# A change to a kernel

A Trainium2 kernel in raw Bass. Each change is traced through the code before it is run; then its result is given, and at the end why.

## The inputs

From the reference program:

~~~python
kernel_name = 'mk_adj_ffn_d1_adj_r2_6eced2'
~~~

The reference program's inputs, by name, type and shape:

~~~text
x: float32 [2048, 512]
adj: float32 [2048, 2048]
L0_ffn_shared_w1: float32 [1024, 512]
L0_ffn_shared_w2: float32 [512, 1024]
L0_ffn_expert_w1: float32 [8, 1024, 512]
L0_ffn_expert_w2: float32 [8, 512, 1024]
L0_ffn_router_w: float32 [8, 512]
L0_ffn_ln_gamma: float32 [512]
L0_ffn_ln_beta: float32 [512]
~~~

## The kernel

This version passes the check below. Parts that the changes do not touch are left out, as marked.

~~~python
from contextlib import ExitStack
import concourse.bass as bass
from concourse import mybir
ALU = mybir.AluOpType
ACT = mybir.ActivationFunctionType
F32 = mybir.dt.float32
F16 = mybir.dt.float16
BF16 = mybir.dt.bfloat16
I32 = mybir.dt.int32
I16 = mybir.dt.int16
AX_X = mybir.AxisListType.X
ds = bass.ds
P = 128
N = 2048
D = 512
F = 1024
E = 8
UNITS = E + 1
NT = N // P
DB = D // P
FB = F // P
EPS = 1e-5
# ... lines 23 to 27 left out
UNROLL = 4
# ... lines 29 to 41 left out
ROUTED_TILES = N // P + E - 1
TILES = NT + ROUTED_TILES
BASE_W = D + 1
RING = 6
AHEAD = RING - 1
PAD = N
ROUTE_TILE = 12
def build(nc, x, adj, adj_t, w1, w2, router_t, gamma, beta, out):
    with ExitStack() as ctx:
        def sb(name, shape, dt):
            return ctx.enter_context(nc.sbuf_tensor(name, shape, dt))
        def sem(name):
            return ctx.enter_context(nc.semaphore(name))
# ... lines 55 to 62 left out
        HALF = REST // 2
# ... lines 64 to 91 left out
        ht = [zf[:, r * D:(r + 1) * D].bitcast(F16) for r in range(4)] + [work[:, 10240:11264], work[:, 11264:12288]]
        xg_z = raw[:, :, :].rearrange("p b (t d) -> p (b t) d", d=D)
        SLOTS = 4
        gb = sb("gb", [P, 2, D], F32)
        xb = sb("xb", [P, 2, D], F32)
        raw_early = [xb[:, :, :].rearrange("p b d -> p (b d)"), raw[:, 0, :], raw[:, 1, :]]
        hb = sb("hb", [P, 2, 2 * D], F16)
        part = [work[:, 0:2 * HALF], work[:, 2 * HALF:4 * HALF], hb[:, 0, :], hb[:, 1, :]]
        part = [v.rearrange("p (h n) -> p h n", h=2) for v in part]
# ... lines 101 to 110 left out
        stb = sb("stb", [P, 2, 6], F32)
        mvb = sb("mvb", [P, 2, 2], F32)
        rb = sb("rb", [P, 2, 2], F32)
        power = sb("power", [P, UNROLL], F32)
# ... lines 115 to 123 left out
        rt = sb("rt", [P, DB, E], F32)
        r3 = sb("r3", [P, DB, 3, E], BF16)
# ... lines 126 to 135 left out
        lg = late([NT, E])
        mx = late([NT])
        ex = late([NT, E])
        se = late([NT])
        gate = late([NT])
        key = late([NT, E])
        top = late([NT])
        hot16 = late([NT + 1, E], F16)
        ahead_of = late([E, E])
        til = late([3, E])
        tili = late([2, E], I32)
        sel = late([NT, E])
        rr = late([2, NT], F16)
        ri = late([3, NT], I32)
        past = late([ROUTED_TILES, E])[0:1, :, :]
        lst = late([ROUTED_TILES], I32)
        tacc = late([ROUTED_TILES])[0:1, :]
        rtr = s2t.rearrange("p (d e) -> p d e", e=E)
        assert taken[0] <= 2 * NT * D // 2
        zero_row = xb[:, :, :].rearrange("p b d -> p (b d)")[:, 0:BASE_W]
# ... lines 156 to 161 left out
        assert taken[0] <= 7 * D
        first_of = sb("first_of", [P, E], F32)
        before = sb("before", [P, E, E], F32)
        unit = sb("unit", [1, TILES], I32)
        bank = [ctx.enter_context(nc.psum_tensor(f"bank{i}", [P, 512], F32)) for i in range(8)]
        acc = [bank[i][:, :] for i in range(8)]
        pst = [bank[6][:, :].bitcast(F16), bank[7][:, :].bitcast(F16)]
        pst16 = [bank[6][:, :].bitcast(I16), bank[7][:, :].bitcast(I16)]
# ... lines 170 to 175 stand in the diff
        x_in = [sem("x_in0"), sem("x_in1")]
        small_in = sem("small_in")
        a_loaded = [sem(f"a_loaded{i}") for i in range(4)]
        t_loaded = [sem(f"t_loaded{i}") for i in range(2)]
        consts = sem("consts")
        const0 = sem("const0")
        tri_ok = sem("tri_ok")
        xh_seq = sem("xh_seq")
# ... lines 184 to 217 left out
        tr_ok = sem("tr_ok")
        turned = sem("turned")
        wt_ok = sem("wt_ok")
        xg_in = sem("xg_in")
        xz_in = [sem("xz_in0"), sem("xz_in1")]
        x1_ok = sem("x1_ok")
        x1_stored = sem("x1_stored")
        ln_seq = sem("ln_seq")
# ... lines 226 to 232 stand in the diff
        h_stored = [sem("h_stored0"), sem("h_stored1")]
        dinvz_ok = sem("dinvz_ok")
        s2_stored = [sem("s2_stored_early"), sem("s2_stored_shared"), sem("s2_stored_late")]
        pads_stored = sem("pads_stored")
        ht_in = [sem(f"ht_in{i}") for i in range(RING)]
        s2_in = [sem("s2_in0"), sem("s2_in1")]
        base_in = [sem("base_in0"), sem("base_in1")]
# ... lines 240 to 251 left out
        r_ok = sem("r_ok")
        l_seq = sem("l_seq")
        l_ok = sem("l_ok")
# ... lines 255 to 265 left out
        dve_waits = sem("dve_waits")
# ... lines 267 to 287 left out
        def early(rnd, s):
            if isinstance(rnd, int) and rnd < 2:
# ... lines 290 to 298 left out
        def by_dma(q):
            return isinstance(q, int) and q < EARLY_CHUNKS and q % 2 == 1
        def turn_count(q):
            return q // 2 + 1 if isinstance(q, int) and q < EARLY_CHUNKS else q + 1 - EARLY_CHUNKS // 2
        def turn_bank(q, b):
            return q // 2 % 2 if isinstance(q, int) and q < EARLY_CHUNKS else b
        def later(g, m, s):
# ... lines 306 to 308 left out
            if isinstance(m, int) and m == MIXED and s == STEPS - 2:
                return q, 2, EARLY0 - 1
            before = m <= MIXED if isinstance(m, int) else g == 0
# ... lines 312 to 314 left out
        def _(sp):
# ... lines 316 to 339 left out
            sp.dma_start(gb[:, 0, :], gamma.rearrange("(a d) -> a d", a=1).to_broadcast([P, D])).then_inc(small_in, 16)
            sp.dma_start(gb[:, 1, :], beta.rearrange("(a d) -> a d", a=1).to_broadcast([P, D])).then_inc(small_in, 16)
            sp.dma_start(rt[:, :, :], router_t.rearrange("(b p) e -> p b e", p=P)).then_inc(small_in, 16)
# ... lines 343 to 371 left out
            def macro(g, m, first):
                c0, nc_ = Y_GROUPS[g][0] * P, Y_GROUPS[g][1] * P
                for s in range(STEPS):
                    j = STEPS * (m - g * NT // STEPS) + s
                    if g == 2:
                        sp.wait_ge(atlo_ok, 2 * NT + j - 2 if j >= 3 else 2 * NT - (j == 0))
                    elif not (first and s < 2):
                        sp.wait_ge(atlo_ok, STEPS * m + s - 1)
                    sp.dma_start(at_end[:, j % 3, :] if g == 2 else at[:, s % 2, 0:nc_],
                                 adjt_j[ds(j, 1), :, c0:c0 + nc_].rearrange("a p n -> (a p) n")
                                 ).then_inc(at_end_loaded[j % 3] if g == 2 else at_loaded[s % 2], 16)
                    if isinstance(m, int) and m == 0 and s < 2:
                        turn(EARLY_CHUNKS - 3 + 2 * s)
                    if not (isinstance(m, int) and m == IDLE):
                        load_w(later(g, m - (g == 2), s), s % 2)
                if g == 0:
                    if first:
                        sp.wait_ge(z_acc, NT)
                    sp.dma_start(xg_r[:, ds(3 * m, 3), :], x_t[:, ds(3 * m, 3), :]).then_inc(xg_in, 16)
            sp.wait_ge(z_acc, Z_GROUPS[0][1])
            def columns_of(n):
                return ht[n % RING].rearrange("p (k t) -> p k t", t=P)
            def load_shared(n):
                if n >= RING:
                    sp.wait_ge(m1_ok, n - RING + 1)
                    sp.wait_ge(r_ok, n - RING + 1)
# ... lines 398 to 402 left out
                sp.dma_start(columns_of(n), h_dram[n * P:(n + 1) * P, :], transpose=True).then_inc(ht_in[n % RING], 16)
            def load_routed(n):
                sp.wait_ge(hrow_got[n % SLOTS], 16 * ((n - NT) // SLOTS) + 16)
                sp.wait_ge(m1_ok, n - RING + 1)
                sp.dma_start(columns_of(n), hslot[n % SLOTS], transpose=True).then_inc(ht_in[n % RING], 16)
            for g in range(2):
                m0 = g * NT // STEPS
                macro(g, m0, g == 0)
                with sp.Fori(m0 + 1, m0 + NT // STEPS) as m:
                    macro(g, m, False)
            for m in range(IDLE, MACROS - 1):
                macro(2, m, False)
            for n in range(2):
                load_shared(n)
            macro(2, MACROS - 1, False)
# ... lines 418 to 421 left out
            for n in range(2, RING):
# ... lines 423 to 428 left out
            for n in range(RING, NT):
# ... lines 430 to 447 left out
        def _(pool):
            def pool_wait(s, value):
                pool.wait_ge(s, value)
                pool.sem_inc(pool_waits, 1)
# ... lines 452 to 464 left out
            nc.gpsimd.memset(power[:, :], -0.5).then_inc(consts, 1)
            nc.gpsimd.affine_select(out=before[:, :, :], in_=before[:, :, :], compare_op=ALU.is_gt, fill=0.0, base=0,
                                    pattern=[[1, E], [-1, E]], channel_multiplier=0).then_inc(consts, 1)
            nc.gpsimd.iota(first_of[:, :], pattern=[[-1, E]], base=E, channel_multiplier=0,
                           allow_small_or_imprecise_dtypes=True).then_inc(consts, 1)
            pool.wait_ge(consts, 7)
            def x_root(batch):
                pool.wait_ge(xv_ok, batch + 1)
                nc.gpsimd.tensor_tensor(r4[:, 1, :], r4[:, 0, :], power[:, :], ALU.pow).then_inc(xr_ok, 1)
            def degree_root(j, b):
                pool.wait_ge(deg_ok, j + 1)
                nc.gpsimd.tensor_tensor(dv[:, b, 3:4], dv[:, b, 2:3], power[:, 0:1], ALU.pow).then_inc(deg_root, 1)
            def add_identity(j):
# ... lines 478 to 485 left out
                nc.gpsimd.tensor_tensor(square, square, ident2[:, :], ALU.add).then_inc(diag_ok, 1)
            degree_root(0, 0)
            add_identity(0)
            x_root(0)
            for i in range(NT // UNROLL - 1):
                for s in range(UNROLL):
                    degree_root(UNROLL * i + s + 1, (s + 1) % 2)
                    add_identity(UNROLL * i + s + 1)
                x_root(i + 1)
# ... lines 495 to 509 stand in the diff
                        pool.wait_ge(h_stored[b], slot_count(t + b, b))
                        nc.gpsimd.tensor_copy(hb[:, b, 0:D], xb[:, b, :]).then_inc(hhi_ok, 1)
                    pool.wait_ge(hhi_ok, t + b + 1)
                    nc.gpsimd.tensor_tensor(hb[:, b, D:2 * D], xb[:, b, :], hb[:, b, 0:D],
                                            ALU.subtract).then_inc(hlo_ok, 1)
                for b in range(2):
                    pool_wait(hlo_ok, t + b + 1)
# ... lines 517 to 523 stand in the diff
            for b in range(2):
                pool.wait_ge(h_stored[b], 16 * NT // 2)
            nc.gpsimd.memset(zero_row, 0.0).then_inc(zero_ok, 1)
            pool.wait_ge(zero_ok, 1)
            pool.dma_start(h_dram[N:N + P, :], zero_row[:, 0:D].bitcast(F16)).then_inc(pads_stored, 16)
            pool.dma_start(base_dram[N:N + P, :], zero_row).then_inc(pads_stored, 16)
            nc.gpsimd.iota(tile_no, pattern=[[1, ROUTED_TILES]], base=0, channel_multiplier=0,
                           allow_small_or_imprecise_dtypes=True).then_inc(route_consts, 1)
# ... lines 532 to 540 left out
            def gather_h(n):
                if n >= NT + SLOTS:
                    pool_wait(ht_in[(n - SLOTS) % RING], 16 * ((n - SLOTS) // RING) + 16)
# ... lines 544 to 569 left out
        def _(act):
# ... lines 571 to 586 left out
            def x_moment(batch, k):
# ... lines 588 to 591 left out
                if not (isinstance(batch, int) and batch == 1 and k == 0):
# ... lines 593 to 602 left out
            def stream_round(i, last):
                for s in range(UNROLL):
                    if not last:
                        for k in BEFORE.get(s, ()):
                            x_moment(i + 1, k)
                    high_s(UNROLL * i + s, s, isinstance(i, int) and i == 0 and s < 2)
                    high_u(i, s)
                    if not last:
# ... lines 611 to 614 left out
            def part_high(k):
# ... lines 616 to 623 left out
                nc.scalar.activation(part[k % 4][:, 0, :], kept[:, k // NT, k % NT, :], ACT.Copy,
# ... lines 625 to 631 left out
            def sums(chunk, b, src, first=False):
# ... lines 633 to 635 left out
                for a in range(2):
                    if not (isinstance(q, int) and q == 0 and a == 0):
                        act.wait_ge(abs_ok, 2 * q + a)
                    nc.scalar.activation(junk[:, :], src[:, a * D:(a + 1) * D], ACT.Abs,
# ... lines 640 to 672 left out
            def high(g, J, b, first=False):
                nc_ = Y_GROUPS[g][1] * P
                src, dst = at[:, b, 0:nc_], hl[:, b, 0, 0:nc_]
                if g == 2:
                    k = J - 2 * NT
                    src, dst = at_end[:, k % 3, :], hl_end[:, k % 3, 0, :]
# ... lines 679 to 684 left out
                nc.scalar.activation(dst, src, ACT.Copy, scale=A_SCALE).then_inc(athi_ok, 1)
            def macro(g, m, first, norm_t=None, x1_from=None):
                high_step = 0 if g < 2 or x1_from is not None else 1
                for s in range(STEPS):
                    b = s % 2
                    if not (first and s < 2) and (s != 1 or x1_from is None):
                        high(g, STEPS * m + s, b)
                    past = g == 2 and not (isinstance(m, int) and m == IDLE)
                    mm = m - past
                    if s >= LAG:
                        if not (isinstance(m, int) and m == IDLE):
                            store_w(later(g, mm, s - LAG), (s - LAG) % 2)
                    elif first and s:
                        store_w(early(ROUNDS - 1, s - LAG + early_count(ROUNDS - 1)), (s - LAG) % 2)
                    elif not (first or isinstance(m, int) and m == IDLE + 1):
                        store_w(later(g, mm - 1, s - LAG + STEPS), (s - LAG) % 2)
                    if not (isinstance(m, int) and m == IDLE):
                        act.wait_ge(raw_loaded[b], 32 * mm + 16 * (s // 2) + 16)
                        sums(later(g, mm, s), b, raw[:, b, :])
                    if norm_t is not None and s == high_step:
                        for e in range(2):
                            h_high(norm_t + e, e)
                    if s == 0 and x1_from is not None:
                        high(g, STEPS * m + 1, 1)
                        store_x1(g - 1, x1_from)
            def h_high(t, b):
                act.wait_ge(h_ok, t + 1)
                if not (isinstance(t, int) and t < 2):
                    act.wait_ge(h_stored[b], slot_count(t, b))
                nc.scalar.activation(hb[:, b, 0:D], xb[:, b, :], ACT.Copy).then_inc(hhi_ok, 1)
# ... lines 715 to 720 left out
            def store_s2(part, c0, c1, base):
                act.wait_ge(s2t_ok, part + 1)
                for k in range(4):
                    act.dma_start(s2_rows[k, c0:c1, :], s2t[32 * k + c0 - base:32 * k + c1 - base, :]
                                  ).then_inc(s2_stored[part], 16)
# ... lines 726 to 730 left out
            macro(0, 0, True)
            store_s2(0, EARLY0, CHUNKS, S2_FROM[0])
            with act.Fori(1, 4) as m:
                macro(0, m, False)
            macro(1, 4, False, x1_from=xg_r[:, 0:6, :])
            store_s2(1, 0, 4, S2_FROM[1])
            act.wait_ge(x1_stored, 48)
            macro(1, 5, False)
            with act.Fori(6, 8) as m:
                macro(1, m, False, 2 * m - 12)
            macro(2, 8, False, 4, x1_from=xg_r[:, 6:12, :])
            act.wait_ge(x1_stored, 96)
            macro(2, 9, False, 6)
            for m in range(10, MACROS):
                macro(2, m, False, 2 * m - 12)
# ... lines 746 to 748 left out
            nc.scalar.activation(junk[:, 0:1], power[:, 0:1], ACT.Silu)
            store_x1(2, xg_z)
            def tile(n, b, lead):
                for half in range(2):
                    act.wait_ge(pre_ok, 2 * n + half + 1)
                    if lead >= 1:
                        act.wait_ge(h1lo_ok, 2 * n + half - 1)
                    cols = slice(half * 512, half * 512 + 512)
                    nc.scalar.activation(h1[:, cols], pre[:, cols], ACT.Silu).then_inc(h1_ok, 1)
# ... lines 758 to 764 stand in the diff
            def shared_store(n, b):
                act.wait_ge(y_ok, n + 1)
                act.dma_start(base_dram[ds(n * P, P), 0:D], base_t[:, b, 0:D]).then_inc(y_stored[b], 16)
            def store_gate():
                act.wait_ge(gate_ok, 1)
                act.dma_start(base_dram[0:N, D:D + 1].rearrange("(t p) a -> p (t a)", p=P), gate,
                              allow_slow_non_contiguous=True).then_inc(gate_stored, 16)
# ... lines 772 to 775 left out
            def shared_tile(n, r):
                tile(n, r % 2, min(n, 2) if isinstance(n, int) else 2)
                if not (isinstance(n, int) and n < 2):
                    next_base(n, r % 2)
                if not (isinstance(n, int) and n == 0):
                    shared_store(n - 1, (r + 1) % 2)
            for n in range(2):
                shared_tile(n, n)
            store_s2(2, 4, EARLY0, S2_FROM[2])
            with act.Fori(1, ROUTE_TILE // 2) as i:
                for b in range(2):
                    shared_tile(2 * i + b, b)
            act.wait_ge(l_ok, NT + 1)
            nc.scalar.activation(ex[:, :, :], lg[:, :, :], ACT.Exp).then_inc(e_ok, 1)
            for n in range(ROUTE_TILE, NT):
                shared_tile(n, n % 2)
# ... lines 792 to 801 left out
        def _(dve):
            def chained(ins, s, value):
                ins.then_inc(s, 1)
                dve.wait_ge(s, value)
            dve.wait_ge(consts, 7)
            def x_stats(batch, s):
                t = UNROLL * batch + s
                chained(nc.vector.bn_stats(st4[:, s, :], xhat[:, ds(t, 1), :].rearrange("p a d -> p (a d)")),
                        xh_seq, XOPS * batch + 2 * s + 1)
                dve.sem_inc(dve_waits, 1)
                nc.vector.bn_aggr(mv4[:, s, :], st4[:, s, :]).then_inc(xh_seq, 1)
            def x_first():
                dve.wait_ge(xh_seq, XOPS)
                nc.vector.tensor_scalar(r4[:, 0, :], mv4[:, :, 1], EPS, None, ALU.add).then_inc(xv_ok, 1)
                chained(nc.vector.tensor_scalar(mv4[:, :, 0], mv4[:, :, 0], -1.0, None, ALU.mult), nm_ok, 1)
            def x_mean(batch):
                dve.wait_ge(xab_ok, 2 * UNROLL * batch - UNROLL)
                nc.vector.tensor_scalar(mv4[:, :, 0], xsum[:, 0, :], -1.0 / D, None, ALU.mult).then_inc(nm_ok, 1)
            def x_var(batch):
                dve.wait_ge(xab_ok, 2 * UNROLL * batch)
                nc.vector.tensor_scalar(r4[:, 0, :], xsum[:, 1, :], 1.0 / D, EPS, ALU.mult, ALU.add).then_inc(xv_ok, 1)
            def x_scales(batch, first):
# ... lines 824 to 827 left out
                nc.vector.tensor_scalar(r4[:, 2, :], r4[:, 1, :], U_SCALE, None, ALU.mult)
                nc.vector.scalar_tensor_tensor(out=r4[:, 3, :], in0=mv4[:, :, 0], scalar=U_SCALE, in1=r4[:, 1, :],
                                               op0=ALU.mult, op1=ALU.mult).then_inc(xc_ok, 1)
            def sums_of(j, s):
# ... lines 832 to 834 left out
                nc.vector.scalar_tensor_tensor(out=a_in[:, s, 0:G0_COLS], in0=a_in[:, s, 0:G0_COLS], scalar=1.0,
                                               in1=t_in[:, b, 0:G0_COLS], op0=ALU.mult, op1=ALU.add,
                                               accum_out=rs[:, b, 0:1]).then_inc(sum_ok, 1)
                halves = lambda v: v.rearrange("p (g n) -> p g n", g=2)
                nc.vector.scalar_tensor_tensor(out=kept[:, :, ds(j, 1), :].rearrange("p g j n -> p g (j n)"),
                                               in0=halves(a_in[:, s, G0_COLS:N]), scalar=1.0,
                                               in1=halves(t_in[:, b, G0_COLS:N]), op0=ALU.mult, op1=ALU.add,
# ... lines 842 to 845 left out
                chained(nc.vector.tensor_scalar(deg, rs[:, b, 0:1], rs[:, b, 1:2], 0.5, ALU.add, ALU.mult), deg_seq, j + 1)
                nc.vector.tensor_scalar(safe, deg, 1.0, 1e-30, ALU.add, ALU.max).then_inc(deg_ok, 1)
            def dinv_of(j, b):
                deg, root = dv[:, b, 1:2], dv[:, b, 3:4]
                dve.wait_ge(deg_root, j + 1)
                nc.vector.scalar_tensor_tensor(out=dinv[:, ds(j, 1)], in0=deg, scalar=-1.0, in1=root,
                                               op0=ALU.is_gt, op1=ALU.mult).then_inc(dinv_ok, 1)
            def lows(j, s):
                b = s % 2
                dve.wait_ge(shi_ok, j + 1)
                nc.vector.scalar_tensor_tensor(out=hl_z[:, b, 1, :], in0=a_in[:, s, 0:G0_COLS], scalar=A_SCALE,
                                               in1=hl_z[:, b, 0, :], op0=ALU.mult, op1=ALU.subtract).then_inc(slo_ok, 1)
                xj = xhat[:, ds(j, 1), :].rearrange("p a d -> p (a d)")
                dve.wait_ge(uhi_ok, j + 1)
                nc.vector.scalar_tensor_tensor(out=u_lo[:, ds(j * D, D)], in0=xj, scalar=dinv[:, ds(j, 1)],
                                               in1=u_hi[:, ds(j * D, D)], op0=ALU.mult,
                                               op1=ALU.subtract).then_inc(ulo_ok, 1)
            def stream_round(i, last):
                for s in range(UNROLL):
                    j = UNROLL * i + s
                    more = s < UNROLL - 1 or not last
                    first = isinstance(i, int) and i == 0 and s == 0
# ... lines 868 to 871 left out
                    if not last and s == 2:
                        x_mean(i + 1)
                    if not last and s == 3:
# ... lines 875 to 879 left out
                if not last:
# ... lines 881 to 893 left out
            nc.vector.tensor_scalar(dinvz[:, :], dinv[:, :], 0.5 / A_SCALE, None, ALU.mult).then_inc(dinvz_ok, 1)
            def part_low(k):
                dve.wait_ge(parthi_ok, k + 1)
                nc.vector.scalar_tensor_tensor(out=part[k % 4][:, 1, :], in0=kept[:, k // NT, k % NT, :],
                                               scalar=A_SCALE, in1=part[k % 4][:, 0, :], op0=ALU.mult,
                                               op1=ALU.subtract).then_inc(partlo_ok, 1)
            def z_low(g):
                t0, count, banks = Z_GROUPS[g]
                for k in range(count):
                    dve.wait_ge(zhi_ok, t0 + k + 1)
                    nc.vector.scalar_tensor_tensor(out=z_lo[:, t0 + k, :], in0=acc[banks[k]],
                                                   scalar=dinvz[:, t0 + k:t0 + k + 1], in1=z_hi[:, t0 + k, :],
                                                   op0=ALU.mult, op1=ALU.subtract).then_inc(zlo_ok, 1)
            def ternary(chunk, b, src, first=False):
# ... lines 908 to 912 left out
                else:
                    k, width, scale, total = 1, F, s2[:, ds(c, 1)], thr[:, b, 1, 1:2]
                    nc.vector.tensor_scalar(total, asum[:, b, 0:1], asum[:, b, 1:2], None, ALU.add).then_inc(w_seq, 1)
                    n += 1
                    dve.wait_ge(w_seq, base + n)
                nc.vector.tensor_scalar(scale, total, 1.0 / width, QMIN, ALU.mult, ALU.max)
                nc.vector.tensor_scalar(thr[:, b, 0, 0:k], total, 1.0 / width, QMIN, ALU.mult, ALU.max).then_inc(w_seq, 1)
# ... lines 920 to 929 left out
                for a in range(k):
                    cols = slice(a * width, (a + 1) * width)
                    words, rows = steps16[:, b, cols], src[:, cols]
# ... lines 933 to 935 left out
                    ins = nc.vector.tensor_scalar(words, rows, thr[:, b, 0, a:a + 1], None, ALU.mult)
                if kind == 1:
                    dve.sem_inc(w_seq, 1)
# ... lines 939 to 952 left out
            early_round(0)
            early_round(1)
            z_low(1)
            early_round(2)
            early_round(3)
            def turn_s2(part, done):
                dve.wait_ge(tern_ok, done)
# ... lines 960 to 993 stand in the diff
                if g == 2:
                    src, dst = at_end[:, (J - 2 * NT) % 3, :], hl_end[:, (J - 2 * NT) % 3, :, :]
# ... lines 996 to 1003 stand in the diff
                        low(g, STEPS * m + s, b)
                    if s == 0 and x1_from is not None:
                        x1_of_group(g - 1, x1_from)
                        low(g, STEPS * m + 1, 1)
# ... lines 1008 to 1014 stand in the diff
                if g < 2:
                    dve.wait_ge(xg_in, 16 * Y_GROUPS[2][0] // 3)
                dve.wait_ge(p2_step, NT * (g + 1))
                for k in range(count):
                    if g == 2 and k % 2 == 0:
                        dve.wait_ge(xz_in[k // 2], 16)
                    nc.vector.scalar_tensor_tensor(out=xg[:, k, :], in0=acc[k], scalar=1.0 / (A_SCALE * U_SCALE),
                                                   in1=x_rows[:, k, :], op0=ALU.mult, op1=ALU.add).then_inc(x1_ok, 1)
            r_n = [0]
            def rstep(ins):
                r_n[0] += 1
                chained(ins, r_seq, r_n[0])
            dve.wait_ge(small_in, 48)
            rstep(nc.vector.tensor_copy(r3[:, :, 0, :], rt[:, :, :]))
            rstep(nc.vector.tensor_tensor(rtr[:, :, :], rt[:, :, :], r3[:, :, 0, :], ALU.subtract))
# ... lines 1030 to 1035 stand in the diff
            macro(0, 0)
            turn_s2(0, EARLY_CHUNKS)
            with dve.Fori(1, 4) as m:
                macro(0, m)
# ... lines 1040 to 1046 stand in the diff
            macro(2, MACROS - 1)
            x1_of_group(2, xg_z)
            LO = 2
            def tile(n, b, shared, lead, u, between=()):
                for half in range(2):
                    dve.wait_ge(m1_ok, n + 1)
                    if lead >= 1:
                        dve.wait_ge(h1_ok, 2 * n + half - 1)
                    nc.vector.tensor_tensor(
                        pre[:, half * 512:(half + 1) * 512].rearrange("p (f t) -> p f t", f=4),
                        ps_h[b][half][:, :].rearrange("p (f t) -> p f t", f=4),
                        s1[:, ds(u * FB + half * 4, 4)].rearrange("p (f a) -> p f a", a=1).to_broadcast([P, 4, P]),
                        ALU.mult).then_inc(pre_ok, 1)
                for work_, *args in between:
                    work_(*args)
                for half in range(2):
                    dve.wait_ge(h1hi_ok, 2 * n + half + 1)
                    cols = slice(half * 512, half * 512 + 512)
# ... lines 1065 to 1074 stand in the diff
                                               op0=ALU.is_equal, op1=ALU.mult).then_inc(l_ok, 1)
            def output(n, b, shared, lead):
                dve.wait_ge(m2_ok, n + 1)
                if shared:
                    if lead == 0:
                        dve.wait_ge(s2_in[1], 16)
                    dve.wait_ge(base_in[b], slot_count(n, b) + 16)
                else:
# ... lines 1083 to 1087 left out
                chained(nc.vector.scalar_tensor_tensor(out=scaled, in0=ps_y[b][:, :], scalar=1.0 / U_SCALE, in1=scale,
                                                       op0=ALU.mult, op1=ALU.mult), y_seq, n + 1)
                if shared:
                    nc.vector.tensor_tensor(base_t[:, b, 0:D], base_t[:, b, 0:D], scaled, ALU.add).then_inc(y_ok, 1)
                else:
                    nc.vector.scalar_tensor_tensor(out=o_t[:, b, :], in0=scaled, scalar=base_t[:, b, D:D + 1],
                                                   in1=base_t[:, b, 0:D], op0=ALU.mult, op1=ALU.add).then_inc(y_ok, 1)
            def shared_tile(n, r, routes=(), between=()):
                lead = min(n, 2) if isinstance(n, int) else 2
                tile(n, r % 2, True, lead, 0, between)
# ... lines 1098 to 1111 stand in the diff
                for b in range(2):
                    shared_tile(2 * i + b, b, [2 * i + b + AHEAD])
            shared_tile(ROUTE_TILE - 2, 0, [NT - 1])
            q = [0]
            def rs_(ins):
                q[0] += 1
                chained(ins, rt_seq, q[0])
            column = lambda v, width: v.rearrange("p (t a) -> p t a", a=1).to_broadcast([P, NT, width])
            dve.wait_ge(l_ok, NT)
            rs_(nc.vector.tensor_reduce(top, key[:, :, :], AX_X, ALU.max))
            nc.vector.memset(hot16[:, NT:NT + 1, :], 0.0)
            nc.vector.tensor_tensor(hot16[:, 0:NT, :], key[:, :, :], column(top, E), ALU.is_equal).then_inc(hot_ok, 1)
            nc.vector.tensor_tensor(lg[:, :, :], lg[:, :, :], column(mx, E), ALU.subtract).then_inc(l_ok, 1)
# ... lines 1125 to 1127 left out
            rs_(nc.vector.tensor_scalar(til[:, 0, :], ps_cnt[:, NT, :], float(P - 1), None, ALU.add))
# ... lines 1129 to 1131 left out
            rs_(nc.vector.tensor_tensor(ahead_of, til[:, 1:2, :].to_broadcast([P, E, E]), before[:, :, :], ALU.mult))
            rs_(nc.vector.tensor_reduce(til[:, 2, :], ahead_of, AX_X, ALU.add))
            rs_(nc.vector.tensor_scalar(til[:, 0, :], til[:, 2, :], float(P), None, ALU.mult))
            rs_(nc.vector.tensor_tensor(sel[:, :, :], ps_cnt[:, 0:NT, :], til[:, 0:1, :].to_broadcast([P, NT, E]),
                                        ALU.add))
            rs_(nc.vector.tensor_tensor(sel[:, :, :], sel[:, :, :], hot16[:, 0:NT, :], ALU.mult))
            rs_(nc.vector.tensor_reduce(top, sel[:, :, :], AX_X, ALU.add))
# ... lines 1139 to 1151 left out
            nc.vector.tensor_tensor(tile_tok, tile_tok, column(tok_pad, ROUTED_TILES), ALU.mult).then_inc(slots_ok, 1)
            dve.wait_ge(e_ok, 1)
            rs_(nc.vector.tensor_reduce(se, ex[:, :, :], AX_X, ALU.add))
            nc.vector.reciprocal(gate, se).then_inc(gate_ok, 1)
            rs_(nc.vector.tensor_tensor(past, tile_no[0:1, :].rearrange("p (t a) -> p t a", a=1
                                                                        ).to_broadcast([1, ROUTED_TILES, E]),
                                        til[0:1, 2:3, :].to_broadcast([1, ROUTED_TILES, E]), ALU.is_ge))
            rs_(nc.vector.tensor_reduce(tacc, past, AX_X, ALU.add))
            nc.vector.tensor_copy(unit[:, NT:TILES], tacc).then_inc(unit_ok, 1)
            def list_of_tokens():
                dve.wait_ge(list_ok, 1)
                nc.vector.tensor_scalar(lst, ps_list, float(PAD), None, ALU.add).then_inc(lst_ok, 1)
            shared_tile(ROUTE_TILE + 1, 1, [], [(list_of_tokens,)])
            for n in range(ROUTE_TILE + 2, NT):
                shared_tile(n, n % 2)
# ... lines 1167 to 1186 left out
        def _(pe):
# ... lines 1188 to 1191 left out
            def block_j(j, s, start, last_one=False):
                pe.wait_ge(ulo_ok, j + 1)
                for k in range(Z_GROUPS[0][1]):
                    c = slice(k * P, (k + 1) * P)
                    last = parts(acc[k], hl_z[:, s % 2, 0, c], hl_z[:, s % 2, 1, c], u_hi[:, ds(j * D, D)],
                                 u_lo[:, ds(j * D, D)], start)
                    if last_one:
                        last.then_inc(z_acc, 1)
                if not last_one:
                    last.then_inc(p1_step, 1)
            pe.wait_ge(consts, 7)
            def turn_w(chunk, b, first):
# ... lines 1204 to 1208 left out
                if not isinstance(q, int) or q >= EARLY_CHUNKS:
# ... lines 1210 to 1212 left out
                for k in range(8):
                    dst = (k % 4) * 2 + k // 4 if kind == 1 else k
                    last = nc.tensor.transpose(pst[bank_][:, dst * P:(dst + 1) * P], tern[:, b, k * P:(k + 1) * P], ident[:, :])
                last.then_inc(tr_ok, 1)
# ... lines 1217 to 1220 left out
            def early_round(g, rnd, first):
                t0, count, banks = Z_GROUPS[g]
                opening, closing = rnd == 2 * (g - 1), rnd == 2 * g - 1
                for k8 in range(ROUND_STEPS):
# ... lines 1225 to 1227 left out
                    for k in range(count):
                        if opens:
                            pe.wait_ge(zlo_ok, EVICTED[g][k])
                        s_jk = [part[k8 % 4][:, h, k * P:(k + 1) * P] for h in range(2)]
                        last = parts(acc[banks[k]], *s_jk, u_hi[:, ds(j * D, D)], u_lo[:, ds(j * D, D)], opens)
                        if closes:
                            last.then_inc(z_acc, 1)
                    if not closes:
                        last.then_inc(rest_step, 1)
# ... lines 1237 to 1248 left out
            Z_LAST = {bank: t0 + k + 1 for t0, count, banks in Z_GROUPS for k, bank in enumerate(banks)}
            def macro(g, m, first):
                t0, count = Y_GROUPS[g]
                for s in range(STEPS):
                    b = s % 2
                    late_turn = first and g == 1 and s == 1
                    idle = isinstance(m, int) and m == IDLE
                    if s and not (late_turn or idle):
                        turn_w(later(g, m - (g == 2), s - 1), (s - 1) % 2, False)
                    elif s == 0 and isinstance(m, int) and m == 0:
                        turn_w(early(ROUNDS - 1, early_count(ROUNDS - 1) - 1), 1, False)
                    elif s == 0 and not (isinstance(m, int) and m == IDLE + 1):
                        turn_w(later(g, m - 1 - (g == 2 and not idle), STEPS - 1), 1, False)
                    pe.wait_ge(atlo_ok, STEPS * m + s + 1)
                    j = STEPS * (m - g * NT // STEPS) + s
                    zj_hi = z_hi[:, ds(j, 1), :].rearrange("p a d -> p (a d)")
                    zj_lo = z_lo[:, ds(j, 1), :].rearrange("p a d -> p (a d)")
                    opens = first and s == 0 and g == 0
                    for k in (2, 3, 4, 5, 0, 1) if opens else range(count):
                        if opens:
                            pe.wait_ge(zlo_ok, Z_LAST[k])
                        if first and s == 0 and g:
                            pe.wait_ge(x1_ok, Y_GROUPS[g - 1][0] + k + 1)
                        c = slice(k * P, (k + 1) * P)
                        s_jk = [(hl_end[:, j % 3, h, c] if g == 2 else hl[:, b, h, c]) for h in range(2)]
                        last = parts(acc[k], *s_jk, zj_hi, zj_lo, first and s == 0)
                    last.then_inc(p2_step, 1)
                    if late_turn:
                        turn_w(later(g, m, 0), 0, False)
            for g in range(2):
                m0 = g * NT // STEPS
                macro(g, m0, True)
                with pe.Fori(m0 + 1, m0 + NT // STEPS) as m:
                    macro(g, m, False)
            for m in range(IDLE, MACROS):
                macro(2, m, m == IDLE)
            turn_w(later(2, MACROS - 2, STEPS - 1), 1, False)
            def columns_in(n):
                pe.wait_ge(ht_in[n % RING], 16 * (n // RING) + 16)
            def first_product(n, u):
# ... lines 1289 to 1292 left out
                for f in range(FB):
                    for d in range(DB):
                        w = w1t[:, ds(u * (4 * CHUNK) + (f // 2) * CHUNK + d * 2 * P + (f % 2) * P, P)]
                        for h in range(2):
                            c = (h * DB + d) * P
                            last = nc.tensor.matmul(ps_h[b][f // 4][:, (f % 4) * P:(f % 4 + 1) * P], w,
                                                    ht[n % RING][:, c:c + P], start=(f % 4 == 0 and d == 0 and h == 0),
                                                    stop=False, skip_group_check=True)
# ... lines 1301 to 1312 stand in the diff
            def second_product(n, u, ahead=None):
                b, nxt = n % 2, None
                pe.wait_ge(h1lo_ok, 2 * n + 2)
                if n >= 2:
                    pe.wait_ge(y_ok, n - 1)
                for f in range(FB):
                    if f == FB // 4 and ahead is not None:
                        nxt = load_unit(ahead)
                    w = w2t[:, ds(u * (4 * CHUNK), 4 * CHUNK)].rearrange("p (d f c) -> p f d c", d=DB, f=FB)[:, f, :, :]
                    for h in range(2):
                        last = nc.tensor.matmul(ps_y[b][:, :].rearrange("p (d c) -> p d c", d=DB),
                                                h1hl[:, b, h, f * P:(f + 1) * P], w,
                                                start=(f == 0 and h == 0), stop=False, skip_group_check=True)
                last.then_inc(m2_ok, 1)
# ... lines 1327 to 1341 left out
            for n in range(2, AHEAD + 1):
# ... lines 1343 to 1346 left out
            for n in range(AHEAD + 1, ROUTE_TILE - 1):
                first_product(n, 0)
                second_product(n - 1, 0)
                logits(n + AHEAD)
# ... lines 1351 to 1354 left out
            nc.tensor.matmul(ps_r[:, CNT0:CNT0 + (NT + 1) * E], tri[:, :], hot_all, start=True, stop=False,
                             skip_group_check=True)
            for t in range(1, NT + 1):
                last = nc.tensor.matmul(ps_r[:, CNT0 + t * E:CNT0 + (NT + 1) * E], ones[:, :],
                                        hot_all[:, 0:(NT + 1 - t) * E], start=False, stop=t == NT, skip_group_check=True)
            last.then_inc(cnt_ok, 1)
# ... lines 1361 to 1364 left out
            for t in range(NT):
                last = nc.tensor.matmul(ps_list, lane_hot[:, :, t], tile_tok[:, t, :], start=t == 0, stop=t == NT - 1,
                                        skip_group_check=True)
            last.then_inc(list_ok, 1)
# ... lines 1369 to 1401 left out
~~~

## The check

Each version is built for the chip and then run in the instruction-level simulator with its race detector on. The run must end, and the outputs must be finite and agree with the reference within bounds. A version can fail by a data race, a semaphore race, a deadlock, NaN or inf, wrong values, a read of memory that it has not written, or a refusal by the build. The simulator fills memory that was never written with NaN and refuses most reads of bytes that still belong to an earlier tile.

## Change 1, to the kernel above

~~~diff
--- before.py
+++ after.py
@@ -170,6 +170,7 @@
         ps_h = [[bank[4], bank[5]], [bank[0], bank[1]]]
         ps_y = [bank[2], bank[3]]
         ps_r = bank[7]
+        ps_lg = [bank[7], bank[6]]
         CNT0, LIST0 = 64, 256
         ps_cnt = bank[7][:, CNT0:CNT0 + (NT + 1) * E].rearrange("p (t e) -> p t e", e=E)
         ps_list = bank[7][:, LIST0:LIST0 + ROUTED_TILES]
@@ -226,7 +227,6 @@
         ln_var = sem("ln_var")
         ln_root = sem("ln_root")
         ln_normed = sem("ln_normed")
-        h_seq = sem("h_seq")
         h_ok = sem("h_ok")
         hhi_ok = sem("hhi_ok")
         hlo_ok = sem("hlo_ok")
@@ -495,15 +495,10 @@
             for s in range(UNROLL - 1):
                 degree_root(NT - UNROLL + s + 1, (s + 1) % 2)
                 add_identity(NT - UNROLL + s + 1)
-            def norm_pair(t, alone=False):
-                for r in range(2):
-                    pool.wait_ge(ln_var, t + r + 1)
-                    nc.gpsimd.tensor_tensor(rb[:, :, 1], rb[:, :, 0], power[:, 0:2], ALU.pow).then_inc(ln_root, 1)
-                for b in range(2):
-                    pool.wait_ge(ln_normed, t + b + 1)
-                    nc.gpsimd.tensor_tensor(xb[:, b, :], xb[:, b, :], gb[:, 0, :], ALU.mult).then_inc(h_seq, 1)
-                    pool.wait_ge(h_seq, t + b + 1)
-                    nc.gpsimd.tensor_tensor(xb[:, b, :], xb[:, b, :], gb[:, 1, :], ALU.add).then_inc(h_ok, 1)
+            def norm_pair(t, alone=False, pair=None):
+                pair = t // 2 if pair is None else pair
+                pool.wait_ge(ln_var, pair + 1)
+                nc.gpsimd.tensor_tensor(rb[:, :, 1], rb[:, :, 0], power[:, 0:2], ALU.pow).then_inc(ln_root, 1)
                 for b in range(2):
                     if alone:
                         pool.wait_ge(h_ok, t + b + 1)
@@ -517,7 +512,7 @@
                     pool.dma_start(h_dram[ds((t + b) * P, P), :], hb[:, b, :]).then_inc(h_stored[b], 16)
             pool.wait_ge(small_in, 48)
             with pool.Fori(0, Y_GROUPS[2][0] // 2) as i:
-                norm_pair(2 * i)
+                norm_pair(2 * i, pair=i)
             norm_pair(12, True)
             norm_pair(14, True)
             pool.wait_ge(hlo_ok, NT)
@@ -758,7 +753,7 @@
                     if lead >= 2:
                         act.wait_ge(m2_ok, n - 1)
                     if lead == 1:
-                        act.wait_ge(ln_seq, 5 * 12 + 6)
+                        act.wait_ge(ln_normed, 14)
                         act.wait_ge(x1_stored, 16 * NT // 2)
                     act.wait_ge(h1_ok, 2 * n + half + 1)
                     nc.scalar.activation(h1hl[:, b, 0, cols], h1[:, cols], ACT.Copy, scale=U_SCALE).then_inc(h1hi_ok, 1)
@@ -960,34 +955,32 @@
                 if part:
                     dve.wait_ge(s2_stored[part - 1], 64)
                 nc.vector.transpose(s2t[:, :], s2[:, S2_FROM[part]:S2_FROM[part] + 32]).then_inc(s2t_ok, 1)
-            def norm_parts(part, t):
+            def norm_parts(part, t, pair=None):
+                pair = t // 2 if pair is None else pair
                 if isinstance(t, int) and t >= 12:
                     x1 = [xg_z[:, t - 12 + b, :] for b in range(2)]
                 else:
                     x1 = [xg_r[:, ds(t + b, 1), :].rearrange("p a d -> p (a d)") for b in range(2)]
-                n = 5 * t + (4 if part == 1 else 0)
-                src = x1
                 if part == 0:
                     dve.wait_ge(x1_ok, t + 2)
-                if part:
-                    src = [xb[:, b, :] for b in range(2)]
-                    dve.wait_ge(ln_root, t + part)
                     for b in range(2):
-                        nc.vector.tensor_scalar(src[b], x1[b] if part == 1 else src[b], mvb[:, b, 0:1], rb[:, b, 1:2],
-                                                ALU.subtract, ALU.mult).then_inc(ln_seq if part == 1 else ln_normed, 1)
-                if part == 2:
+                        nc.vector.bn_stats(stb[:, b, :], x1[b]).then_inc(ln_seq, 1)
+                    for b in range(2):
+                        dve.wait_ge(ln_seq, 2 * t + 1 + b)
+                        dve.sem_inc(dve_waits, 1)
+                        nc.vector.bn_aggr(mvb[:, b, :], stb[:, b, :]).then_inc(ln_seq, 1)
+                    dve.wait_ge(ln_seq, 2 * t + 4)
+                    nc.vector.tensor_scalar(rb[:, :, 0], mvb[:, :, 1], 1.0 + EPS, EPS * EPS, ALU.mult,
+                                            ALU.add).then_inc(ln_var, 1)
                     return
+                dve.wait_ge(ln_root, pair + 1)
                 for b in range(2):
-                    if part == 1:
-                        dve.wait_ge(ln_seq, n + 1 + b)
-                    nc.vector.bn_stats(stb[:, b, :], src[b]).then_inc(ln_seq, 1)
-                n += 2 if part == 1 else 0
+                    nc.vector.scalar_tensor_tensor(out=xb[:, b, :], in0=x1[b], scalar=mvb[:, b, 0:1], in1=gb[:, 0, :],
+                                                   op0=ALU.subtract, op1=ALU.mult).then_inc(ln_normed, 1)
                 for b in range(2):
-                    dve.wait_ge(ln_seq, n + 1 + b)
-                    dve.sem_inc(dve_waits, 1)
-                    nc.vector.bn_aggr(mvb[:, b, :], stb[:, b, :]).then_inc(ln_seq, 1)
-                dve.wait_ge(ln_seq, n + 4)
-                nc.vector.tensor_scalar(rb[:, :, 0], mvb[:, :, 1], EPS, None, ALU.add).then_inc(ln_var, 1)
+                    dve.wait_ge(ln_normed, t + b + 1)
+                    nc.vector.scalar_tensor_tensor(out=xb[:, b, :], in0=xb[:, b, :], scalar=rb[:, b, 1:2],
+                                                   in1=gb[:, 1, :], op0=ALU.mult, op1=ALU.add).then_inc(h_ok, 1)
             def low(g, J, b):
                 nc_ = Y_GROUPS[g][1] * P
                 src, dst = at[:, b, 0:nc_], hl[:, b, :, 0:nc_]
@@ -996,8 +989,8 @@
                 dve.wait_ge(athi_ok, J + 1)
                 nc.vector.scalar_tensor_tensor(out=dst[:, 1, :], in0=src, scalar=A_SCALE, in1=dst[:, 0, :],
                                                op0=ALU.mult, op1=ALU.subtract).then_inc(atlo_ok, 1)
-            NORM_STEPS = {0: (), 1: (0, 1, 2), 2: (0, 2, 3)}
-            def macro(g, m, norm_t=None, x1_from=None):
+            NORM_STEPS = {0: (), 1: (0, 2), 2: (0, 2)}
+            def macro(g, m, norm_t=None, x1_from=None, norm_pair=None):
                 for s in range(STEPS):
                     b = s % 2
                     if not (isinstance(m, int) and m == 0 and s < 2) and (s != 1 or x1_from is None):
@@ -1008,7 +1001,7 @@
                     if not (isinstance(m, int) and m == IDLE):
                         ternary(later(g, m - (g == 2), s), b, raw[:, b, :])
                     if norm_t is not None and s in NORM_STEPS[g]:
-                        norm_parts(NORM_STEPS[g].index(s), norm_t)
+                        norm_parts(NORM_STEPS[g].index(s), norm_t, norm_pair)
             def x1_of_group(g, xg):
                 t0, count = Y_GROUPS[g]
                 x_rows = xg if g < 2 else raw[:, :, :].rearrange("p b (t d) -> p (b t) d", d=D)
@@ -1030,6 +1023,7 @@
             rstep(nc.vector.tensor_copy(r3[:, :, 1, :], rtr[:, :, :]))
             rstep(nc.vector.tensor_tensor(rtr[:, :, :], rtr[:, :, :], r3[:, :, 1, :], ALU.subtract))
             nc.vector.tensor_copy(r3[:, :, 2, :], rtr[:, :, :]).then_inc(r3_ok, 1)
+            dve.wait_ge(small_in, 48)
             low(0, 0, 0)
             z_low(2)
             low(0, 1, 1)
@@ -1040,7 +1034,7 @@
             turn_s2(1, EARLY_CHUNKS + 4 * STEPS)
             macro(1, 4, x1_from=xg_r[:, 0:6, :])
             with dve.Fori(5, 8) as m:
-                macro(1, m, 2 * m - 10)
+                macro(1, m, 2 * m - 10, norm_pair=m - 5)
             macro(2, 8, 6, x1_from=xg_r[:, 6:12, :])
             for m in range(9, MACROS - 1):
                 macro(2, m, 2 * m - 10)
@@ -1065,10 +1059,11 @@
                     nc.vector.scalar_tensor_tensor(out=h1hl[:, b, 1, cols], in0=h1[:, cols], scalar=U_SCALE,
                                                    in1=h1hl[:, b, 0, cols], op0=ALU.mult,
                                                    op1=ALU.subtract).then_inc(h1lo_ok, 1)
-            def route(n):
+            def route(n, r=None):
+                lgs = ps_lg[(n if r is None else r) % 2]
                 row = lambda v: v[:, ds(n, 1), :].rearrange("p a e -> p (a e)")
                 dve.wait_ge(r_ok, n + 1)
-                chained(nc.vector.tensor_reduce(row(lg), ps_r[:, 0:3 * E].rearrange("p (a e) -> p e a", e=E),
+                chained(nc.vector.tensor_reduce(row(lg), lgs[:, 0:3 * E].rearrange("p (a e) -> p e a", e=E),
                                                 AX_X, ALU.add), l_seq, LO * n + 1)
                 chained(nc.vector.tensor_reduce(mx[:, ds(n, 1)], row(lg), AX_X, ALU.max), l_seq, LO * n + 2)
                 nc.vector.scalar_tensor_tensor(out=row(key), in0=row(lg), scalar=mx[:, ds(n, 1)], in1=first_of[:, :],
@@ -1098,14 +1093,13 @@
                 if not (isinstance(n, int) and n == 0):
                     output(n - 1, (r + 1) % 2, True, min(n - 1, 2) if isinstance(n, int) else 2)
                 for t in routes:
-                    route(t)
+                    route(t, None if isinstance(t, int) else r + AHEAD)
             shared_tile(0, 0, [], [(route, 0), (norm_parts, 0, 12)])
             turn_s2(2, 2 * CHUNKS)
             norm_parts(1, 12)
-            shared_tile(1, 1, [2], [(route, 1), (norm_parts, 2, 12)])
-            norm_parts(0, 14)
+            shared_tile(1, 1, [2], [(route, 1), (norm_parts, 0, 14)])
             shared_tile(2, 0, [4], [(route, 3), (norm_parts, 1, 14)])
-            shared_tile(3, 1, [6], [(route, 5), (norm_parts, 2, 14)])
+            shared_tile(3, 1, [6], [(route, 5)])
             shared_tile(4, 0, [8], [(route, 7)])
             shared_tile(5, 1, [10], [(route, 9)])
             with dve.Fori(3, ROUTE_TILE // 2 - 1) as i:
@@ -1301,12 +1295,13 @@
                 last.then_inc(m1_ok, 1)
             def logits(n):
                 columns_in(n)
-                if n:
-                    pe.wait_ge(l_ok, n)
+                if n >= 2:
+                    pe.wait_ge(l_ok, n - 1)
+                lgs = ps_lg[n % 2]
                 for d in range(DB):
                     for h in range(2):
                         c = (h * DB + d) * P
-                        last = nc.tensor.matmul(ps_r[:, 0:3 * E], ht[n % RING][:, c:c + P],
+                        last = nc.tensor.matmul(lgs[:, 0:3 * E], ht[n % RING][:, c:c + P],
                                                 r3[:, d, :, :].rearrange("p a e -> p (a e)"),
                                                 start=(d == 0 and h == 0), stop=False, skip_group_check=True)
                 last.then_inc(r_ok, 1)
~~~

### Trace

1. Hunks in order.
 - `ps_lg = [bank[7], bank[6]]`: a second PSUM bank for the logits.
 - `h_seq` is dropped.
 - Pool `norm_pair`: one power per pair; the gamma and beta work leaves Pool; a `pair` argument is added.
 - The Pool loop passes `pair=i`.
 - ACT guard in `tile`: `ln_seq` 66 becomes `ln_normed` 14.
 - `norm_parts`: three parts become two; touches `stb`, `mvb`, `rb`, `xb`, `gb`, `ln_seq`, `ln_var`, `ln_root`, `ln_normed`, `h_ok`.
 - `NORM_STEPS` and `macro` get the new step list and the pair.
 - A DVE wait on `small_in` is added before `low(0, 0, 0)`.
 - `route` reads `ps_lg[parity]`.
 - The shared tile calls are rearranged.
 - `logits` writes `ps_lg[n % 2]` and waits for `l_ok` at n - 1.

2. Is the arithmetic still that of two normalisations? The old code normalised x1 with r1 = (v+e)^-0.5, then normalised the result again. After the first pass the variance is v/(v+e) and the mean is 0, up to rounding. The product of the two scales is (v+e)^-0.5 · (v/(v+e)+e)^-0.5 = (v + e·v + e²)^-0.5. The new line computes `mvb[:, :, 1], 1.0 + EPS, EPS * EPS, ALU.mult, ALU.add`, which is v(1+e)+e², and Pool raises it to -0.5. Then `(x1 - mean) * gamma` is followed by `* rb + beta`. The values agree.

3. Counts of `ln_seq`. Each pair adds two stats and two aggregates, so the base at tile t is 2t. For t=0 the waits are 1, 2, then 4; for t=6 (base 12) they are 13, 14, 16; for t=14 (base 28) they are 29, 30, 32. The increments come in the order stats0, stats1, aggr0, aggr1, all from the FIFO Vector queue. Can aggr0 stand in for stats1 in the wait for 2t+2? It is issued after stats1 on the same strictly in-order engine, so no other set of completions reaches that count first.

4. Pair semaphores. In the Fori over m=5,6,7, t=0,2,4 and `norm_pair=m - 5` gives 0,1,2. Then macro 8 has t=6, pair 3; m=9,10 give t=8,10, pairs 4,5, assuming 12 macros from four group-2 macros after 8. The calls with 12 and 14 give pairs 6 and 7. Pool's loop runs i=0..5, then 12 and 14, so pairs 0..7. `ln_var` and `ln_root` each rise once per pair and are awaited at pair+1, up to 8. `ln_normed` and `h_ok` rise twice per pair, so the wait `t + b + 1` matches.

5. Does the next pair overwrite `xb` while ACT or Pool still reads it? Part 1 begins with `dve.wait_ge(ln_root, pair + 1)`. Pool issues that power only after leaving the previous `norm_pair`, which ends in `pool_wait(hlo_ok, t + b + 1)` for both b. The low subtraction itself waited for `hhi_ok`, hence for ACT's read. Closed by that chain, even though Pool's own gamma and beta writes are gone.

6. Does Pool rewrite `rb[:, :, 1]` while DVE still reads it as a scalar? The last reader is the second operation of part 1, which increments `h_ok`. ACT or Pool waits for `h_ok`, `hhi_ok` follows, then `hlo_ok`, and Pool waits for that before the next power. The removed Pool wait on `ln_normed` is therefore replaced by a longer chain. `rb[:, :, 0]`, rewritten by the next part 0, was read by Pool before `ln_root`, which DVE has already awaited. `mvb` is written and read by DVE alone: the fresh value is fenced by `ln_seq` 2t+4, and the reads are covered by the wait for `ln_normed`, `t + b + 1`, before the next pair overwrites it.

7. New operands. `gb` on DVE: two broadcast loads plus the router load raise `small_in` to 48. The wait before `rstep` already stands, and the added one repeats it before any macro. Inputs are fp32 in SBUF starting at partition 0, so the different-quadrant hang on the Vector page of the Trainium skill does not arise. In-place `xb` with equal output and input pattern is elementwise. The first operation's result is read after `ln_normed, t + b + 1`, which covers the same-engine read-after-write.

8. Can DVE and ACT block each other? At macro m, part 1 sits at step 2 and needs Pool to finish the previous pair, hence ACT's `h_high` of that pair. ACT runs it at macro m, step 0 (or 1 for group 2): for DVE m=6, t=2, ACT is at m=6 with t=0. ACT's step 0 and 1 work needs DVE only up to those steps. The previous pair's `h_ok` came at macro m-1, step 2. No cycle; part 1 moved later in group 1, which only helps this.

9. ACT guard `ln_normed, 14`. The old 66 was 60 + 4 + 2, the end of the first scaling reads of x1 for tiles 12 and 13. Now 14 is the end of the new first operations of pair 6, which are DVE's last reads of those rows. What `h1hl` aliases is in left-out lines, but the same reads are covered. Who supplies it? `norm_parts(1, 12)` runs before `shared_tile(1, ...)`, and its `ln_root` 7 follows `ln_var` 7 from tile 0's `between`. Tiles 14 and 15 were read later in the old order than now, so that aliasing is not made worse.

10. Tail order: `norm_parts(0, 14)` runs in tile 1, part 1 in tile 2. `ln_root` 8 needs Pool to finish pair 12 alone: `h_ok` 13 and 14 exist by then, and the hb copies wait only on stores. `zero_row` reuses `xb` after `hlo_ok, NT`, beyond all DVE accesses. Left-out lines could mention `ln_seq` or `h_seq`; nothing printed does so wrongly.

11. Logits banks by hand. n=0 goes to bank 7, n=1 to bank 6 with no `l_ok` wait, n=2 to bank 7 after `l_ok` 1, n=3 to bank 6 after `l_ok` 2, n=15 to bank 6 after 14. Route(n-2) read the same bank and increments `l_ok` last, after chained reductions. Reader parity: integer n uses n; in the Fori, `r + AHEAD` = b+5, and 2i+b+5 has the same parity (11 is odd with b=0, 14 even with b=1). The routes run 0 to 15 in order. PE writing one bank while DVE reads the other is the different-bank case the PSUM page allows.

12. Is bank 6 free at n=1? Its latest earlier tenants are the transposes `pst[0]`. The last turn uses b=1, bank 7, and the turn before it bank 6. The drain copies are left out. Logits(0) already overwrites bank 7, whose drain is of the later turn; if one engine drains in queue order, bank 6's drain came before. Bank 4, 5, 0, 1 carry `ps_h` and 2, 3 carry `ps_y`, so nothing printed touches bank 6 during the tiles. The first matmul has `start=True`, so stale bits and data do not matter.

13. Does the later count matmul in bank 7, with `start=True`, disturb open logits? The count operand `hot_ok` comes after `dve.wait_ge(l_ok, NT)`, when every logit was read.

14. Weighing: no printed line gives a fault. The riskiest new access is logits(1) into bank 6, closed by the drain order of step 12 as far as the printed lines reach; next is the `xb` rewrite, closed by `pool_wait(hlo_ok, t + b + 1)`. The forecast is a pass, with the left-out lines as residue.

Verdict before the run: it passes the check (chance of passing: 86 in 100).

### Result

The version passed the check. It also gave the right result on a Trainium2 chip.

## Why change 1 passed

A near version failed with a data race:

~~~text
PsumBankConflict: PSUM bank conflict (core 0): PE WRITE(bank7) and the earlier DVE READ(bank7) both use PSUM bank 7, partitions 0-31, and nothing orders them: the earlier instruction is DVE instruction #673 and engine PE is only synchronized with DVE instructions through #668.
Prior Instruction I-4368 : DVE TensorReduce wait:S[r_ok]>=1 out=[dt.float32@zreg_set+6658:[[8192, 128], [1, 8]]] in=[dt.float32@bank7_set:[[512, 128], [1, 8], [8, 3]]] op=AluOpType.add axis=AxisListType.X  update:S[l_seq]++1
[cut]
~~~

From that version to this one:

~~~diff
--- before.py
+++ after.py
@@ -171,4 +171,5 @@
         ps_y = [bank[2], bank[3]]
         ps_r = bank[7]
+        ps_lg = [bank[7], bank[6]]
         CNT0, LIST0 = 64, 256
         ps_cnt = bank[7][:, CNT0:CNT0 + (NT + 1) * E].rearrange("p (t e) -> p t e", e=E)
@@ -1060,8 +1061,8 @@
                                                    op1=ALU.subtract).then_inc(h1lo_ok, 1)
             def route(n, r=None):
-                c = (n if r is None else r) % 2 * 3 * E
+                lgs = ps_lg[(n if r is None else r) % 2]
                 row = lambda v: v[:, ds(n, 1), :].rearrange("p a e -> p (a e)")
                 dve.wait_ge(r_ok, n + 1)
-                chained(nc.vector.tensor_reduce(row(lg), ps_r[:, c:c + 3 * E].rearrange("p (a e) -> p e a", e=E),
+                chained(nc.vector.tensor_reduce(row(lg), lgs[:, 0:3 * E].rearrange("p (a e) -> p e a", e=E),
                                                 AX_X, ALU.add), l_seq, LO * n + 1)
                 chained(nc.vector.tensor_reduce(mx[:, ds(n, 1)], row(lg), AX_X, ALU.max), l_seq, LO * n + 2)
@@ -1093,5 +1094,5 @@
                     output(n - 1, (r + 1) % 2, True, min(n - 1, 2) if isinstance(n, int) else 2)
                 for t in routes:
-                    route(t, r + AHEAD if not isinstance(t, int) else t)
+                    route(t, None if isinstance(t, int) else r + AHEAD)
             shared_tile(0, 0, [], [(route, 0), (norm_parts, 0, 12)])
             turn_s2(2, 2 * CHUNKS)
@@ -1297,9 +1298,9 @@
                 if n >= 2:
                     pe.wait_ge(l_ok, n - 1)
-                slot = n % 2 * 3 * E
+                lgs = ps_lg[n % 2]
                 for d in range(DB):
                     for h in range(2):
                         c = (h * DB + d) * P
-                        last = nc.tensor.matmul(ps_r[:, slot:slot + 3 * E], ht[n % RING][:, c:c + P],
+                        last = nc.tensor.matmul(lgs[:, 0:3 * E], ht[n % RING][:, c:c + P],
                                                 r3[:, d, :, :].rearrange("p a e -> p (a e)"),
                                                 start=(d == 0 and h == 0), stop=False, skip_group_check=True)
~~~

The change lets PE run logits one tile ahead. The parent had `if n:` with `pe.wait_ge(l_ok, n)`, so every earlier `route` had finished before PE wrote `ps_r` again. Now `if n >= 2:` waits for `n - 1` only, so logits(1) has no `l_ok` wait and may run while `route(0)` still reads.

What keeps that legal is `ps_lg = [bank[7], bank[6]]`, used with the same parity by `logits` and `route`. Logits(2), the next write to bank 7, waits for `l_ok` 1, which `route(0)` raises after its chained reductions.

The near version had the relaxed wait but placed both tiles in `ps_r`, at columns 0 to 23 and 24 to 47 of bank 7. Its message names DVE TensorReduce #673, waiting for `r_ok` 1 and reading from the start of bank 7: `route(0)`. The PE write is not named. Likely it is logits(1), since logits(2) waits for `l_ok` 1.

The deciding rule is that PSUM conflicts are counted by bank and quadrant, not by address. The message applies it, and the Trainium skill's PSUM page states it, disjoint columns included. On a chip the near version is not run.

The trace in hindsight. Step 11 decided it: banks alternate, `l_ok` at n - 1 covers the previous user of each bank, and `r + AHEAD` keeps the parity.

False in step 4: "four group-2 macros after 8". Three follow, 9, 10 and 11; four counts 8 itself. The total of 12 holds.

False in step 8: "(or 1 for group 2)" for macro 8, whose `x1_from` gives step 0.

False in step 9: "Tiles 14 and 15 were read later in the old order than now". Only the first stats read moved earlier; the last x1 read sits in `shared_tile(2, ...)` in both.

Step 12 guessed one draining engine, and step 9 left the aliasing of `h1hl` open, both on left-out lines. The passing run reported no fault at either.

To carry over. When a wait between PE and a PSUM reader is relaxed by one tile so that two tiles are in flight, check that they lie in different banks, since disjoint columns of one bank still conflict, and that writer and reader choose the bank by the same parity, also inside a runtime loop.
